# A change to a kernel

A Trainium2 kernel in raw Bass. Each change is traced through the code before it is run; then its result is given, and at the end why.

## The inputs

From the reference program:

~~~python
kernel_name = 'mk_cond_resid_d2_seqx_r2_8d4c5d'
~~~

The reference program's inputs, by name, type and shape:

~~~text
x: float32 [8, 1024, 512]
itok_BxS_0_999: int32 [8, 1024]
itok_BxS_0_4: int32 [8, 1024]
cond_512: float32 [8, 256]
cond_64: float32 [8, 64]
fside_Bx32_0: float32 [8, 32]
mask_BxS_ik0: int32 [8, 1024]
L0_cond_pw_g: float32 [500, 512]
L0_cond_pw_b: float32 [500, 512]
L0_cond_cp_g: float32 [5, 512]
L0_cond_cp_b: float32 [5, 512]
L0_cond_tm_g: float32 [5, 512]
L0_cond_tm_b: float32 [5, 512]
L0_cond_ms_g: float32 [3, 512]
L0_cond_ms_b: float32 [3, 512]
L0_cond_mem_W1: float32 [256, 512]
L0_cond_mem_b1: float32 [512]
L0_cond_mem_W2: float32 [512, 512]
L0_cond_mem_b2: float32 [512]
L0_cond_mem_g: float32 [512]
L0_cond_mem_be: float32 [512]
L0_cond_noi_W1: float32 [64, 512]
L0_cond_noi_b1: float32 [512]
L0_cond_noi_W2: float32 [512, 512]
L0_cond_noi_b2: float32 [512]
L0_cond_noi_g: float32 [512]
L0_cond_noi_be: float32 [512]
L0_cond_res_W1: float32 [32, 512]
L0_cond_res_b1: float32 [512]
L0_cond_res_W2: float32 [512, 512]
L0_cond_res_b2: float32 [512]
L0_cond_res_g: float32 [512]
L0_cond_res_be: float32 [512]
L0_cond_int_W1: float32 [3072, 512]
L0_cond_int_b1: float32 [512]
L0_cond_int_W2: float32 [512, 512]
L0_cond_int_b2: float32 [512]
L0_cond_int_g: float32 [512]
L0_cond_int_be: float32 [512]
L0_cond_aw: float32 [6]
L1_cond_weight: float32 [512, 512]
L1_cond_bias: float32 [512]
L1_cond_affine_w: float32 [512, 256]
L1_cond_affine_b: float32 [512]
~~~

## The kernel

This version passes the check below. Parts that the changes do not touch are left out, as marked.

~~~python
from contextlib import ExitStack
import concourse.bass as bass
from concourse import mybir
F32 = mybir.dt.float32
F32R = mybir.dt.float32r
I32 = mybir.dt.int32
U16 = mybir.dt.uint16
ALU = mybir.AluOpType
ACT = mybir.ActivationFunctionType
AX = mybir.AxisListType
P = 128
D = 512
C = D // P
BATCH, SEQ = 8, 1024
TOKENS = BATCH * SEQ
TILES = TOKENS // P
GROUP = 512
TPG = GROUP // P
GROUPS = TOKENS // GROUP
KINDS, SCALES = 5, 3
QUAD = 32
TROWS = 3 * QUAD
HALF = P // 2
EPS = 1e-5
DEMOD_EPS = 1e-8
CLAMP = 256.0
GAIN = 1.0 / 16.0
MAGIC = 1597463007.0
COL_G, COL_BE, COL_B2, COL_BIAS, COL_AFFB, COL_B1 = range(6)
GBUF, GCBUF = 3, 1
# ... lines 31 to 39 left out
def build(nc, x, x_turned, sel, idx_pw, idx_k, pw_table, cp_table, mlp_x, mem_w1, noi_res_w1, mlp_w2, mlp_rows, row_src,
          tab_src, int_w1, int_w2, cols_in, b2_row, aw, weight_t, affine_t, eye, sel_cmp, out):
    with ExitStack() as ctx:
        def sb(name, shape, dt=F32):
            return ctx.enter_context(nc.sbuf_tensor(name, shape, dt))
        def sem(name):
            return ctx.enter_context(nc.semaphore(name))
        wname = ("t", "s", "h", "x", "w2", "l1")
        rname = ("a", "b", "c")
        with ExitStack() as before:
            def early(name, shape):
                return before.enter_context(nc.sbuf_tensor(name, shape, F32))[:]
# ... lines 52 to 116 left out
        pre = ctx.enter_context(nc.psum_tensor("pre", [P, C, GROUP], F32))
        uy = ctx.enter_context(nc.psum_tensor("uy", [P, 2, GROUP], F32))
        turn = ctx.enter_context(nc.psum_tensor("turn", [P, 2, GROUP], F32))
# ... lines 120 to 150 left out
        v_done, rows_hi, rows_ready, b_used = sem("v_done"), sem("rows_hi"), sem("rows_ready"), sem("b_used")
        sq_added, sq_folded, sum_hi, sum_lo, var_read, root_ready = (
            sem(n) for n in ("sq_added", "sq_folded", "sum_hi", "sum_lo", "var_read", "root_ready"))
        t_raw, t_hi, t_lo, t_used = sem("t_raw"), sem("t_hi"), sem("t_lo"), sem("t_used")
        s_raw, s_hi, s_lo, s_used = sem("s_raw"), sem("s_hi"), sem("s_lo"), sem("s_used")
# ... lines 156 to 164 left out
        def after(eng, s, n):
            if n > 0:
                eng.wait_ge(s, n)
        def filled(eng, *use):
            eng.wait_ge(turn_filled, use_of[use] + 1)
            return turn[:, use_of[use] % 2, :]
        def u_use(i, o):
            return 8 * i + o - (C if i == GROUPS - 1 else 0)
        def y_use(i, o):
            return 8 * i + C + o + (C if i == GROUPS - 2 else 0)
        def y_place(i, o):
            return tmp["b"][:, o, :] if i == GROUPS - 2 else ug[:, o, :]
        def x1_ring(i):
            return "c" if i == GROUPS - 1 else "a"
# ... lines 179 to 188 left out
        def xt_tile(t):
            return x_stage[t] if t in x_stage else xt[:, t % 2, :]
        def xt_arrived(eng, t):
            if t in x_stage:
                eng.wait_ge(ld[f"x{t}"], 16)
            else:
                eng.wait_ge(xt_loaded[t % 2], 16 * (t // 2 + 1 - (t > 3)))
        def gb_slot(t):
            return t - (t > 3)
        def gb_tile(t):
            return gb_stage if t == 3 else gb[:, gb_slot(t) % GBUF]
        def gb_sem(t):
            return ld["gb3"] if t == 3 else gb_loaded[gb_slot(t) % GBUF]
        def gb_arrived(eng, t):
            eng.wait_ge(gb_sem(t), 16 if t == 3 else 16 * (gb_slot(t) // GBUF + 1))
        def gc_tile(t):
            return gc_stage[t] if t in gc_stage else gc[:, t % GCBUF, :]
        def gc_sem(t):
            return ld[f"gc{t}"] if t in gc_stage else gc_loaded[t % GCBUF]
        def gc_arrived(eng, t):
            eng.wait_ge(gc_sem(t), 16 if t < 3 else 16 * (t - 1))
        h_high = lo["c"][:].rearrange("p j (c t) -> p j c t", c=C)
        h_rest = hi["c"][:].rearrange("p j (c t) -> p j c t", c=C)
        def apart(t):
            return gb_tile(t)[:, 0, :].bitcast(U16)
        def turned(t):
            i, j = t // TPG, t % TPG
            place = whole["b"][:, j + 1, :] if j < 2 or (j == 2 and i > 1) else tmp["c"][:, j, :]
            return place.bitcast(U16)
        def turn_landed(eng, t):
            eng.wait_ge(halves_turned[t % TPG], 16 * (t // TPG))
        def xT_arrived(eng, i, c):
            eng.wait_ge(xT_loaded[i % 2][c], 16 * (i // 2 + 1))
# ... lines 222 to 225 left out
            def put(name, place, source):
                sp.dma_start(place, source).then_inc(ld[name], 16)
            def square(w):
                return w.rearrange("(c p) d -> p c d", p=P)
            def w1_part(k):
                return square(int_w1[k * D:(k + 1) * D, :])
            def put_part(n, k, part):
                some = C // len(w_loaded[n])
                sp.dma_start(raw_w[n][:, part * some:(part + 1) * some, :], w1_part(k)[:, part * some:(part + 1) * some, :]).then_inc(
                    w_loaded[n][part], 16)
            def load_xt(t):
                if t > 3:
                    sp.wait_ge(a1_done, t - 3 if t < 6 else t - 1)
                sp.dma_start(xt_tile(t), x[t * P:(t + 1) * P, :]).then_inc(xt_loaded[t % 2], 16)
            def load_xT(i, c):
                if i > 1:
                    sp.wait_ge(out_stored[c], 16 * (i - 1))
                sp.dma_start(xT[:, i % 2, c, :], x_turned[c * P:(c + 1) * P, i * GROUP:(i + 1) * GROUP]).then_inc(
                    xT_loaded[i % 2][c], 16)
            def load_sel(i):
                after(sp, rows_ready, i)
                sp.dma_start(sel_in[:], sel[:, i * GROUP:(i + 1) * GROUP]).then_inc(sel_loaded, 16)
            def store(i, c):
                sp.wait_ge(y_done, i * C + c + 1)
                sp.dma_start(out[c * P:(c + 1) * P, i * GROUP:(i + 1) * GROUP], xT[:, i % 2, c, :]).then_inc(out_stored[c], 16)
            def turn_tile(t):
                i, j = t // TPG, t % TPG
                sp.wait_ge(halves_apart, t - TPG + 1)
                if j < 2 or (j == 2 and i > 1):
                    sp.wait_ge(pre_ready, i * C)
                else:
                    sp.wait_ge(u_ready, i * C)
                sp.dma_start_transpose(turned(t).rearrange("p (g k) -> p g k", k=P), apart(t)).then_inc(halves_turned[j], 16)
            def turn_rows(i):
                sp.wait_ge(e_ready, (i + 1) * TPG)
                sp.wait_ge(x1_raw, (i - 1) * C)
                sp.dma_start_transpose(numbers_turned.rearrange("p (g k) -> p g k", k=P), numbers_apart).then_inc(rows_turned, 16)
# ... lines 263 to 340 left out
        def _(pool):
# ... lines 342 to 355 left out
            def gather_gc(t):
                if t > 2:
                    pool.wait_ge(q_done, 1 if t == 3 else t)
                pool.indirect_dma_start(gc_tile(t), None, cp_table,
                                        bass.IndirectOffsetOnAxis(k_ids[:, t:t + 1], 0)).then_inc(gc_sem(t), 16)
            def rstd_x(t):
                if t >= 4:
                    pool.wait_ge(a_done, t - 3)
                pool.wait_ge(x_var, t + 1)
                nc.gpsimd.tensor_tensor(stat[:, t % 4, 0:1], vex[:, t % 4, :], half[:], ALU.pow).then_inc(x_rstd, 1)
            def rstd_a(t):
                pool.wait_ge(a_var, t + 1)
                after(pool, gate_done, t - 1)
                nc.gpsimd.tensor_tensor(ra[:, t % 2, :], vea[:, t % 2, :], half[:], ALU.pow).then_inc(a_rstd, 1)
            def low_h_weights(c):
                pool.wait_ge(hi_done["h"], c + 1)
                nc.gpsimd.tensor_tensor(w_lo["h"][:, c, :], raw_w["h"][:, c, :], w_hi["h"][:, c, :].bitcast(F32),
                                        ALU.subtract).then_inc(lo_done["h"], 1)
# ... lines 374 to 408 left out
            for i in range(1, GROUPS):
                f = (i + 1) * TPG
                more = i + 1 < GROUPS
                gather_gb(f - 1)
                gather_gc(f - 1)
                rstd_a(f - 1)
                if more:
                    gather_gb(f)
                    gather_gb(f + 1)
# ... lines 418 to 431 left out
        def _(act):
            def put(name, place, source):
                act.dma_start(place, source).then_inc(ld[name], 16)
            def high(n, c, scale):
                act.wait_ge(w_loaded[n][c * len(w_loaded[n]) // C], 16)
                nc.scalar.activation(w_hi[n][:, c, :], raw_w[n][:, c, :], ACT.Copy, scale=scale).then_inc(hi_done[n], 1)
            def table_high(n):
                act.wait_ge(ld[f"tab_{n}"], 16)
                nc.scalar.activation(tab[n][:], tab_raw[n], ACT.Copy).then_inc(tab_hi[n], 1)
            def gate(t):
                act.wait_ge(q_done, t + 1)
                act.wait_ge(a_rstd, t + 1)
                nc.scalar.activation(gb_tile(t)[:, 1, :], gb_tile(t)[:, 0, :], ACT.Copy, scale=ra[:, t % 2, :]).then_inc(gate_done, 1)
            def split_t(i, c):
                act.wait_ge(t_raw, i * C + c + 1)
                nc.scalar.activation(hi["a"][:, c, :], tmp["a"][:, c, :], ACT.Copy).then_inc(t_hi, 1)
            def split_s(i, c):
                act.wait_ge(s_raw, i * C + c + 1)
                if i and 0 < c < 3 + (i > 1):
                    act.wait_ge(halves_joined, (i - 1) * TPG + c)
                nc.scalar.activation(hi["b"][:, c, :], tmp["b"][:, c, :], ACT.Copy).then_inc(s_hi, 1)
            def part_halves(t):
                act.wait_ge(gate_done, t + 1)
                nc.scalar.activation(apart(t).rearrange("p (s d) -> p s d", s=2), gb_tile(t)[:, 1, :].bitcast(U16).rearrange("p (d s) -> p s d", s=2),
                                     ACT.Copy).then_inc(halves_apart, 1)
            def join_halves(t):
                turn_landed(act, t)
                act.wait_ge(u_ready, t // TPG * C)
                nc.scalar.activation(whole["c"][:, t % TPG, :].bitcast(U16).rearrange("p (d s) -> p s d", s=2),
                                     turned(t).rearrange("p (s d) -> p s d", s=2), ACT.Copy).then_inc(halves_joined, 1)
            def split_h(i, j):
                if i == 0:
                    src = filled(act, "h", i, j)
                else:
                    act.wait_ge(halves_joined, (i - 1) * TPG + j + 1)
                    src = whole["c"][:, j, :]
                nc.scalar.activation(lo["c"][:, j, :], src, ACT.Copy).then_inc(h_hi, 1)
            def split_x(i, c):
                xT_arrived(act, i, c)
                act.wait_ge(s_used, i * C + c + 1)
                nc.scalar.activation(hi["b"][:, c, :], xT[:, i % 2, c, :], ACT.Copy).then_inc(x_hi, 1)
            def join_rows(i):
                act.wait_ge(rows_turned, 16 * (i - 1))
                src = numbers_turned[0:TROWS].rearrange("p (j s k) -> p j s k", j=TPG, s=2)
                nc.scalar.activation(numbers_apart[0:TROWS].rearrange("p (j k s) -> p j s k", j=TPG, s=2), src, ACT.Copy).then_inc(rows_joined, 1)
            def split_rows(i):
                act.wait_ge(v_done, i + 1)
                after(act, b_used, i)
                nc.scalar.activation(rows[0:TROWS, :], sel_in[:].bitcast(F32), ACT.Copy).then_inc(rows_hi, 1)
            def hidden(i, o):
                act.wait_ge(pre_ready, i * C + o + 1)
                act.wait_ge(h_used, (i + 1) * C)
                nc.scalar.activation(tmp["c"][:, o, :], pre[:, o, :], ACT.Silu, bias=biasc[:, o, i // 2:i // 2 + 1]).then_inc(hid_raw, 1)
                act.wait_ge(hid_raw, i * C + o + 1)
                nc.scalar.activation(hi["c"][:, o, :], tmp["c"][:, o, :], ACT.Copy).then_inc(hid_hi, 1)
            def u_out(i, o):
                act.wait_ge(u_ready, i * C + o + 1)
                if o < 3:
                    after(act, root_ready, i)
                else:
                    act.wait_ge(sq_added, 3 * i + 1)
                nc.scalar.activation(sq[o], uy[:, u_use(i, o) % 2, :], ACT.Square, bias=b2c[:, 0, o:o + 1]).then_inc(sq_done, 1)
                after(act, y_done, min(i - 1, GROUPS - 3) * C + o + 1)
                nc.scalar.activation(ug[:, o, :], uy[:, o % 2, :], ACT.Identity, bias=b2c[:, 1, o:o + 1],
                                     scale=cols[:, COL_G, o:o + 1]).then_inc(uy_read, 1)
            def split_sum(i):
                act.wait_ge(sq_folded, i + 1)
                nc.scalar.activation(sum_r[0:HALF, 0, :], sq0[0:HALF, :], ACT.Copy).then_inc(sum_hi, 1)
            def read_var(i):
                bank = filled(act, "var", i)
                nc.scalar.activation(sq[2], bank, ACT.Copy).then_inc(var_read, 1)
            def add_be(i, c):
                act.wait_ge(x_lo, i * C + c + 1)
                nc.scalar.activation(xT[:, i % 2, c, :], xT[:, i % 2, c, :], ACT.Identity, bias=cols[:, COL_BE, c:c + 1]).then_inc(xbe_done, 1)
            def split_x1(i, c):
                act.wait_ge(x1_raw, i * C + c + 1)
                if i + 1 < GROUPS:
                    act.wait_ge(t_used, (i + 1) * C + c + 1)
                else:
                    act.wait_ge(u_ready, GROUPS * C)
                nc.scalar.activation(hi[x1_ring(i)][:, c, :], xT[:, i % 2, c, :], ACT.Copy, scale=style[:, c, i // 2:i // 2 + 1]).then_inc(x1_hi, 1)
            def y_out(i, o):
                act.wait_ge(y_ready, i * C + o + 1)
                act.wait_ge(x1_raw, i * C + o + 1)
                if i == GROUPS - 2:
                    act.wait_ge(pre_ready, GROUPS * C)
                bank = pre[:, o, :] if i == GROUPS - 1 else uy[:, o % 2, :]
                nc.scalar.activation(y_place(i, o), bank, ACT.Identity, bias=cols[:, COL_BIAS, o:o + 1],
                                     scale=dcoef[:, o, i // 2:i // 2 + 1]).then_inc(uy_read, 1)
# ... lines 521 to 554 left out
            nc.scalar.activation(mh[TROWS:P, :], uy[TROWS:P, 0, :], ACT.Copy).then_inc(mlp_act, 1)
            split_s(0, 2)
            split_h(0, 0)
            high("s", 3, wsm[:, 5:6])
            act.wait_ge(mlp1_add, 1)
            nc.scalar.activation(mh[0:TROWS, :], mh[0:TROWS, :], ACT.Silu).then_inc(mlp_act, 1)
            gate(1)
            split_s(0, 3)
            split_h(0, 1)
            gate(2)
            act.wait_ge(w_loaded["h"][0], 16)
            nc.scalar.activation(raw_w["h"], raw_w["h"], ACT.Copy, scale=wsm[:, 0:1]).then_inc(h_scaled, 1)
            act.wait_ge(h_scaled, 1)
            split_h(0, 2)
            for c in range(C):
                high("h", c, 1.0)
            gate(3)
            act.wait_ge(ld["row"], 16)
            nc.scalar.activation(row_hi, row_raw.rearrange("p (n c r) -> p n c r", n=3, c=C), ACT.Copy).then_inc(row_hi_done, 1)
            split_h(0, 3)
            split_x(0, 0)
            split_x(0, 1)
            split_x(0, 2)
            split_x(0, 3)
            act.wait_ge(mlp2_mm, 1)
            act.wait_ge(ld["w_r"], 16)
            nc.scalar.activation(wsum, wr_in, ACT.Copy, scale=wsm[:, 4:5]).then_inc(wr_scaled, 1)
            act.wait_ge(wx_sum, 1)
            nc.scalar.activation(w_hi["x"][:], wsum, ACT.Copy).then_inc(hi_done["x"], 1)
            act.wait_ge(batch_mm, 1)
            nc.scalar.activation(mh[0:TROWS, :], uy[0:TROWS, 0, :], ACT.Copy).then_inc(batch_copied, 1)
            act.wait_ge(w2_mean, 1)
            act.wait_ge(lo_done["x"], 1)
            for c in range(C):
                nc.scalar.activation(w_hi["w2"][:, c, :], raw_w["w2"][:, c, :], ACT.Identity, bias=ssum[:, c:c + 1]).then_inc(hi_done["w2"], 1)
            act.wait_ge(table_mm, 1)
            nc.scalar.activation(brow_lo, uy[QUAD:2 * QUAD, 1, :], ACT.Copy).then_inc(low_copied, 1)
            gate(4)
            act.wait_ge(bias_ready, 1)
            hidden(0, 0)
            act.wait_ge(ld["w_l1"], 16)
            nc.scalar.activation(squares, raw_w["l1"], ACT.Square).then_inc(l1_sq, 1)
            hidden(0, 1)
            hidden(0, 2)
            filled(act, "batch")
            nc.scalar.activation(mh, filled(act, "dsum"), ACT.Copy).then_inc(dsum_copied, 1)
            for c in range(2):
                nc.scalar.activation(w_hi["l1"][:, c, :], raw_w["l1"][:, c, :], ACT.Copy).then_inc(hi_done["l1"], 1)
            hidden(0, 3)
            for c in range(2, C):
                nc.scalar.activation(w_hi["l1"][:, c, :], raw_w["l1"][:, c, :], ACT.Copy).then_inc(hi_done["l1"], 1)
            split_rows(1)
            gate(5)
            part_halves(4)
            act.wait_ge(b2_ready, 1)
            filled(act, "dcoef")
            u_out(0, 0)
            split_t(1, 0)
            u_out(0, 1)
            part_halves(5)
            add_be(0, 0)
            split_t(1, 1)
            add_be(0, 1)
            u_out(0, 2)
            for i in range(1, GROUPS):
                n, more = i + 1, i + 1 < GROUPS
                t = i * TPG
                u_out(i - 1, 3)
                split_t(i, 2)
                join_halves(t)
                split_t(i, 3)
                split_sum(i - 1)
                split_s(i, 0)
                if i == 1:
                    gate(t + 2)
                    part_halves(t + 2)
                split_h(i, 0)
                join_halves(t + 1)
                split_s(i, 1)
                read_var(i - 1)
                split_h(i, 1)
                if i == 1:
                    add_be(0, 2)
                else:
                    join_halves(t + 2)
                split_s(i, 2)
                gate(t + 3)
                part_halves(t + 3)
                if i == 1:
                    add_be(0, 3)
                    split_s(i, 3)
                    join_halves(t + 2)
                    split_h(i, 2)
                else:
                    split_h(i, 2)
                    split_s(i, 3)
                join_halves(t + 3)
                split_h(i, 3)
                for c in range(C):
                    split_x1(i - 1, c)
                for c in range(C):
                    split_x(i, c)
                if more:
                    y_out(i - 1, 0)
                add_be(i, 0)
                if more:
                    y_out(i - 1, 1)
                    gate(n * TPG)
                    y_out(i - 1, 2)
                    part_halves(n * TPG)
                    y_out(i - 1, 3)
                hidden(i, 0)
                if more:
                    gate(n * TPG + 1)
                    part_halves(n * TPG + 1)
                hidden(i, 1)
                add_be(i, 1)
                hidden(i, 2)
                if more:
                    join_rows(n)
                add_be(i, 2)
                hidden(i, 3)
                if more:
                    split_rows(n)
                u_out(i, 0)
                add_be(i, 3)
                if more:
                    gate(n * TPG + 2)
                u_out(i, 1)
                if more:
                    split_t(n, 0)
                    part_halves(n * TPG + 2)
                u_out(i, 2)
                if more:
                    split_t(n, 1)
            i = GROUPS - 1
            u_out(i, 3)
            y_out(i - 1, 0)
            y_out(i - 1, 1)
            split_x1(i, 0)
            split_x1(i, 1)
            y_out(i - 1, 2)
            split_x1(i, 2)
            y_out(i - 1, 3)
            split_x1(i, 3)
            for o in range(C):
                y_out(i, o)
        @block.vector
        def _(dve):
            steps = [0]
            def link(ins):
                steps[0] += 1
                ins.then_inc(step, 1)
                dve.wait_ge(step, steps[0])
            def low(n, c, scale):
                dve.wait_ge(hi_done[n], c + 1)
                nc.vector.scalar_tensor_tensor(out=w_lo[n][:, c, :], in0=raw_w[n][:, c, :], scalar=scale, in1=w_hi[n][:, c, :].bitcast(F32),
                                               op0=ALU.mult, op1=ALU.subtract).then_inc(lo_done[n], 1)
            def low_table(n):
                dve.wait_ge(tab_hi[n], 1)
                q = slice(QUAD, 2 * QUAD)
                nc.vector.tensor_tensor(tab[n][q, :], tab_raw[n][q, :], tab[n][q, :].bitcast(F32), ALU.subtract).then_inc(tab_ready[n], 1)
            def x_moment(t):
                xt_arrived(dve, t)
                link(nc.vector.bn_stats(raw6[:, 0, :], xt_tile(t)))
                link(nc.vector.bn_aggr(mvx[:, t % 4, :], raw6[:, 0, :]))
                nc.vector.tensor_scalar(vex[:, t % 4, :], mvx[:, t % 4, 1:2], EPS, None, ALU.add).then_inc(x_var, 1)
            def expand_stat(t):
                dve.wait_ge(x_rstd, t + 1)
                link(nc.vector.scalar_tensor_tensor(out=stat[:, t % 4, 1:2], in0=mvx[:, t % 4, 0:1], scalar=-1.0, in1=stat[:, t % 4, 0:1],
                                                    op0=ALU.mult, op1=ALU.mult))
                if TPG <= t < 3 * TPG:
                    dve.wait_ge(turn_filled, use_of["rows", t // TPG - 1] + 1)
                if t < 2 * TPG:
                    src = stat[:, t % 4, :].unsqueeze(1).unsqueeze(3).to_broadcast([P, 3, 4, 8])
                    nc.vector.tensor_copy(expand[:, t % 4], src).then_inc(e_ready, 1)
                else:
                    src = stat[:, t % 4, :].bitcast(U16).rearrange("p (q s) -> p s q", s=2)
                    src = src.unsqueeze(2).unsqueeze(4).to_broadcast([P, 2, 4, 4, 8])
                    place = numbers_apart[:, t % 4 * 2 * P:(t % 4 + 1) * 2 * P]
                    nc.vector.tensor_copy(place.rearrange("p (s n q k) -> p s n q k", s=2, n=4, q=4), src).then_inc(e_ready, 1)
            def first_norm(t):
                dve.wait_ge(x_rstd, t + 1)
                gb_arrived(dve, t)
                g, b = gb_tile(t)[:, 0, :], gb_tile(t)[:, 1, :]
                nc.vector.scalar_tensor_tensor(out=g, in0=xt_tile(t), scalar=mvx[:, t % 4, 0:1], in1=g,
                                               op0=ALU.subtract, op1=ALU.mult).then_inc(a1_done, 1)
                dve.wait_ge(a1_done, t + 1)
                nc.vector.scalar_tensor_tensor(out=g, in0=g, scalar=stat[:, t % 4, 0:1], in1=b,
                                               op0=ALU.mult, op1=ALU.add).then_inc(a_done, 1)
                dve.wait_ge(a_done, t + 1)
                link(nc.vector.bn_stats(raw6[:, 1, :], g))
                link(nc.vector.bn_aggr(mva[:, t % 2, :], raw6[:, 1, :]))
                after(dve, a_rstd, t - 1)
                nc.vector.tensor_scalar(vea[:, t % 2, :], mva[:, t % 2, 1:2], EPS, None, ALU.add).then_inc(a_var, 1)
            def second_norm(t):
                gc_arrived(dve, t)
                g = gb_tile(t)[:, 0, :]
                nc.vector.scalar_tensor_tensor(out=g, in0=g, scalar=mva[:, t % 2, 0:1], in1=gc_tile(t),
                                               op0=ALU.subtract, op1=ALU.mult).then_inc(q_done, 1)
            def pick_rows(i):
                if i < 2:
                    numbers = filled(dve, "rows", i)[0:TROWS, :]
                else:
                    dve.wait_ge(rows_joined, i - 1)
                    numbers = sq12[0:TROWS, 1, :]
                dve.wait_ge(sel_loaded, 16 * (i + 1))
                nc.vector.scalar_tensor_tensor(out=sel_in[:].bitcast(F32), in0=sel_in[:], scalar=cmp[:, 0:1], in1=numbers,
                                               op0=ALU.is_equal, op1=ALU.mult).then_inc(v_done, 1)
            def low_rows(i):
                dve.wait_ge(rows_hi, i + 1)
                q = slice(2 * QUAD, TROWS)
                nc.vector.tensor_tensor(rows[q, :], sel_in[q, :].bitcast(F32), rows[q, :].bitcast(F32), ALU.subtract).then_inc(rows_ready, 1)
            def make_t(i, c):
                bank = filled(dve, "gt", i, c)
                xT_arrived(dve, i, c)
                if i == 0:
                    dve.wait_ge(vmat_ready, 1)
                elif i == 1:
                    dve.wait_ge(t_used, C)
                else:
                    dve.wait_ge(y_ready, (i - 1) * C)
                nc.vector.tensor_tensor(tmp["a"][:, c, :], bank, xT[:, i % 2, c, :], ALU.mult).then_inc(t_raw, 1)
            def low_t(i, c):
                dve.wait_ge(t_hi, i * C + c + 1)
                nc.vector.tensor_tensor(lo["a"][:, c, :], tmp["a"][:, c, :], hi["a"][:, c, :].bitcast(F32), ALU.subtract).then_inc(t_lo, 1)
            def make_s(i, c):
                bank = filled(dve, "gs", i, c)
                xT_arrived(dve, i, c)
                after(dve, pre_ready, i * C)
                nc.vector.tensor_tensor(tmp["b"][:, c, :], bank, xT[:, i % 2, c, :], ALU.mult).then_inc(s_raw, 1)
            def low_s(i, c):
                dve.wait_ge(s_hi, i * C + c + 1)
                nc.vector.tensor_tensor(lo["b"][:, c, :], tmp["b"][:, c, :], hi["b"][:, c, :].bitcast(F32), ALU.subtract).then_inc(s_lo, 1)
            def low_h(i, j):
                src = filled(dve, "h", i, j) if i == 0 else whole["c"][:, j, :]
                dve.wait_ge(h_hi, i * TPG + j + 1)
                nc.vector.tensor_tensor(hi["c"][:, j, :], src, lo["c"][:, j, :].bitcast(F32), ALU.subtract).then_inc(h_lo, 1)
            def low_x(i, c):
                dve.wait_ge(x_hi, i * C + c + 1)
                nc.vector.tensor_tensor(lo["b"][:, c, :], xT[:, i % 2, c, :], hi["b"][:, c, :].bitcast(F32), ALU.subtract).then_inc(x_lo, 1)
            def low_hid(i, o):
                dve.wait_ge(hid_hi, i * C + o + 1)
                nc.vector.tensor_tensor(lo["c"][:, o, :], tmp["c"][:, o, :], hi["c"][:, o, :].bitcast(F32), ALU.subtract).then_inc(hid_lo, 1)
            def add_square(i, k):
                dve.wait_ge(sq_done, i * C + k + 1)
                after(dve, sq_added, 3 * i + k - 1)
                if k < 3:
                    nc.vector.tensor_tensor(sq0[:], sq0[:], sq[k], ALU.add).then_inc(sq_added, 1)
                else:
                    nc.vector.scalar_tensor_tensor(out=sq0[:], in0=sq[k], scalar=C * EPS, in1=sq0[:],
                                                   op0=ALU.add, op1=ALU.add).then_inc(sq_added, 1)
            def fold_sum(i):
                dve.wait_ge(sq_added, 3 * i + 3)
                nc.vector.tensor_tensor(sq0[0:HALF, :], sq0[0:HALF, :], sq0[HALF:P, :], ALU.add).then_inc(sq_folded, 1)
            def low_sum(i):
                dve.wait_ge(sum_hi, i + 1)
                nc.vector.tensor_tensor(sum_r[HALF:P, 0, :], sq0[0:HALF, :], sum_r[0:HALF, 0, :].bitcast(F32), ALU.subtract).then_inc(sum_lo, 1)
            def begin_root(v, y, h):
                link(nc.vector.tensor_scalar(y.bitcast(I32), v.bitcast(I32), -0.5, MAGIC, ALU.mult, ALU.add))
                link(nc.vector.tensor_tensor(h, y, y, ALU.mult))
                link(nc.vector.tensor_tensor(h, v, h, ALU.mult))
                link(nc.vector.scalar_tensor_tensor(out=h, in0=h, scalar=-10.0 / 3.0, in1=h, op0=ALU.add, op1=ALU.mult))
            def end_root(v, y, h):
                link(nc.vector.scalar_tensor_tensor(out=y, in0=h, scalar=5.0, in1=y, op0=ALU.add, op1=ALU.mult))
                link(nc.vector.tensor_tensor(h, y, y, ALU.mult))
                link(nc.vector.scalar_tensor_tensor(out=h, in0=h, scalar=-27.0 / 1024.0, in1=v, op0=ALU.mult, op1=ALU.mult))
                return nc.vector.scalar_tensor_tensor(out=y, in0=h, scalar=9.0 / 16.0, in1=y, op0=ALU.add, op1=ALU.mult)
            def find_root(i, between):
                dve.wait_ge(var_read, i + 1)
                begin_root(sq[2], root[:], sq0[:])
                between()
                end_root(sq[2], root[:], sq0[:]).then_inc(root_ready, 1)
            def make_x1(i, c):
                dve.wait_ge(uy_read, u_use(i, c) + 1)
                if i + 1 < GROUPS:
                    dve.wait_ge(root_ready, i + 1)
                    rstd = root[:]
                else:
                    rstd = filled(dve, "root", i)
                link(nc.vector.tensor_tensor(ug[:, c, :], ug[:, c, :], rstd, ALU.mult))
                dve.wait_ge(xbe_done, i * C + c + 1)
                nc.vector.tensor_tensor(xT[:, i % 2, c, :], ug[:, c, :], xT[:, i % 2, c, :], ALU.add).then_inc(x1_raw, 1)
            def low_x1(i, c):
                dve.wait_ge(x1_hi, i * C + c + 1)
                nc.vector.scalar_tensor_tensor(out=lo[x1_ring(i)][:, c, :], in0=xT[:, i % 2, c, :], scalar=style[:, c, i // 2:i // 2 + 1],
                                               in1=hi[x1_ring(i)][:, c, :].bitcast(F32), op0=ALU.mult, op1=ALU.subtract).then_inc(x1_lo, 1)
            def all_x1(i):
                make_x1(i, 0)
                make_x1(i, 1)
                low_x1(i, 0)
                make_x1(i, 2)
                low_x1(i, 1)
                make_x1(i, 3)
                low_x1(i, 2)
                low_x1(i, 3)
            def finish(i, o):
                dve.wait_ge(uy_read, y_use(i, o) + 1)
                place = y_place(i, o)
                link(nc.vector.tensor_scalar(place, place, CLAMP, -CLAMP, ALU.min, ALU.max))
                nc.vector.tensor_tensor(xT[:, i % 2, o, :], place, xT[:, i % 2, o, :], ALU.add).then_inc(y_done, 1)
            nc.vector.memset(tmp["a"][:, 0, 0:2], 1.0 / D).then_inc(vmat_set, 1)
            link(nc.vector.memset(stat[:, :, 2:3], 1.0))
            link(nc.vector.memset(stat[:, :, 3:4], 0.0))
            x_moment(0)
            x_moment(1)
            expand_stat(0)
            x_moment(2)
            expand_stat(1)
            dve.wait_ge(ld["aw"], 16)
            link(nc.vector.tensor_reduce(soft[:, 2, 1:2], soft[:, 0, :], AX.X, ALU.max))
            nc.vector.tensor_scalar(soft[:, 2, 0:1], soft[:, 2, 1:2], -1.0, None, ALU.mult).then_inc(aw_max, 1)
            x_moment(3)
            expand_stat(2)
            dve.wait_ge(aw_exp, 1)
            link(nc.vector.tensor_reduce(soft[:, 2, 2:3], soft[:, 1, :], AX.X, ALU.add))
            nc.vector.reciprocal(soft[:, 2, 3:4], soft[:, 2, 2:3]).then_inc(aw_ready, 1)
            expand_stat(3)
            dve.wait_ge(aw_ready, 1)
            nc.vector.tensor_scalar(wsm, soft[:, 1, :], soft[:, 2, 3:4], None, ALU.mult).then_inc(aw_ready, 1)
            dve.wait_ge(ld["cmp"], 16)
            pick_rows(0)
            low_table("t")
            low_rows(0)
            dve.wait_ge(aw_ready, 2)
            make_t(0, 0)
            make_t(0, 1)
            low("t", 0, wsm[:, 1:2])
            low_t(0, 0)
            make_t(0, 2)
            low("t", 1, wsm[:, 1:2])
            low_t(0, 1)
            low_table("s")
            make_t(0, 3)
            low("t", 2, wsm[:, 1:2])
            low_t(0, 2)
            low("t", 3, wsm[:, 1:2])
            low_t(0, 3)
            make_s(0, 0)
            first_norm(0)
            make_s(0, 1)
            low("s", 0, wsm[:, 5:6])
            low_s(0, 0)
            second_norm(0)
            make_s(0, 2)
            low("s", 1, wsm[:, 5:6])
            low_s(0, 1)
            first_norm(1)
            dve.wait_ge(mlp1_mm, 1)
            dve.wait_ge(ld["mrows"], 16)
            nc.vector.tensor_tensor(mh[0:TROWS, :], uy[0:TROWS, 0, :], mrows[:, 0, :], ALU.add).then_inc(mlp1_add, 1)
            second_norm(1)
            low_h(0, 0)
            low("s", 2, wsm[:, 5:6])
            low_s(0, 2)
            first_norm(2)
            make_s(0, 3)
            low("s", 3, wsm[:, 5:6])
            low_s(0, 3)
            second_norm(2)
            bank = filled(dve, "mlp_h").rearrange("p (c r) -> p c r", c=C)
            nc.vector.tensor_copy(mhT, bank[:, :, 0:TROWS]).then_inc(mlp_hT, 1)
            dve.wait_ge(ld["cols"], 16)
            nc.vector.scalar_tensor_tensor(out=style[:], in0=bank[:, :, TROWS:TROWS + BATCH], scalar=GAIN,
                                           in1=cols[:, COL_AFFB, :].unsqueeze(2).to_broadcast([P, C, BATCH]),
                                           op0=ALU.mult, op1=ALU.add).then_inc(style_ready, 1)
            low_h(0, 1)
            first_norm(3)
            second_norm(3)
            low_h(0, 2)
            low_h(0, 3)
            dve.wait_ge(style_ready, 1)
            style4 = style[:].unsqueeze(2).to_broadcast([P, C, 4, BATCH])
            nc.vector.tensor_tensor(sstyle.rearrange("p c (r b) -> p c r b", b=BATCH), style4, style4, ALU.mult).then_inc(style_ready, 1)
            dve.wait_ge(mlp2_mm, 1)
            link(nc.vector.tensor_tensor(mh[0:TROWS, :], uy[0:TROWS, 0, :], mrows[:, 1, :], ALU.add))
            link(nc.vector.bn_stats(raw6[0:TROWS, 2, :], mh[0:TROWS, :]))
            link(nc.vector.bn_aggr(crow[0:TROWS, 0:2], raw6[0:TROWS, 2, :]))
            nc.vector.tensor_scalar(crow[0:TROWS, 2:3], crow[0:TROWS, 1:2], EPS, None, ALU.add).then_inc(c_var, 1)
            for c in range(C):
                low_x(0, c)
            dve.wait_ge(c_rs, 1)
            link(nc.vector.tensor_scalar(mh[0:TROWS, :], mh[0:TROWS, :], crow[0:TROWS, 0:1], crow[0:TROWS, 3:4], ALU.subtract, ALU.mult))
            link(nc.vector.tensor_tensor(mh[0:TROWS, :], mh[0:TROWS, :], mrows[:, 2, :], ALU.mult))
            nc.vector.tensor_tensor(mh[0:TROWS, :], mh[0:TROWS, :], mrows[:, 3, :], ALU.add).then_inc(c_ready, 1)
            dve.wait_ge(wr_scaled, 1)
            dve.wait_ge(ld["w_m"], 16)
            link(nc.vector.scalar_tensor_tensor(out=wsum.rearrange(flat), in0=wm_in.rearrange(flat), scalar=wsm[:, 2:3],
                                                in1=wsum.rearrange(flat), op0=ALU.mult, op1=ALU.add))
            bank = filled(dve, "mlp_c")
            for m in range(3):
                quad = slice(QUAD * m, QUAD * (m + 1))
                src = bank[:, 0:C * TROWS].rearrange("p (c r) -> p c r", c=C)[:, :, quad]
                nc.vector.tensor_scalar(mhT[:, :, quad], src, wsm[:, 2 + m:3 + m], None, ALU.mult).then_inc(cT_ready, 1)
            x_moment(4)
            dve.wait_ge(ld["w_n"], 16)
            nc.vector.scalar_tensor_tensor(out=wsum.rearrange(flat), in0=wn_in.rearrange(flat), scalar=wsm[:, 3:4],
                                           in1=wsum.rearrange(flat), op0=ALU.mult, op1=ALU.add).then_inc(wx_sum, 1)
            dve.wait_ge(ld["w_w2"], 16)
            link(nc.vector.tensor_reduce(ssum[:], raw_w["w2"], AX.X, ALU.add))
            nc.vector.tensor_scalar(ssum[:], ssum[:], -1.0 / D, None, ALU.mult).then_inc(w2_mean, 1)
            x_moment(5)
            expand_stat(4)
            expand_stat(5)
            dve.wait_ge(batch_mm, 1)
            dve.wait_ge(hi_done["x"], 1)
            nc.vector.tensor_tensor(w_lo["x"][:].rearrange(flat), wsum.rearrange(flat), w_hi["x"][:].bitcast(F32).rearrange(flat),
                                    ALU.subtract).then_inc(lo_done["x"], 1)
            first_norm(4)
            second_norm(4)
            dve.wait_ge(table_mm, 1)
            dve.wait_ge(low_copied, 1)
            link(nc.vector.tensor_tensor(brow, uy[0:QUAD, 1, :], brow_lo, ALU.add))
            link(nc.vector.tensor_copy(tab["b"][0:QUAD, :], brow))
            link(nc.vector.tensor_copy(tab["b"][2 * QUAD:TROWS, :], brow))
            nc.vector.tensor_tensor(tab["b"][QUAD:2 * QUAD, :], brow, tab["b"][0:QUAD, :].bitcast(F32), ALU.subtract).then_inc(tab_ready["b"], 1)
            bank = filled(dve, "batch")
            nc.vector.tensor_tensor(biasc[:], bank[:, 0:C * QUAD].rearrange("p (c r) -> p c r", c=C)[:, :, 0:BATCH],
                                    cols[:, COL_B1, :].unsqueeze(2).to_broadcast([P, C, BATCH]), ALU.add).then_inc(bias_ready, 1)
            first_norm(5)
            second_norm(5)
            x_moment(6)
            x_moment(7)
            expand_stat(6)
            for c in range(C):
                dve.wait_ge(hi_done["w2"], c + 1)
                nc.vector.scalar_tensor_tensor(out=w_lo["w2"][:, c, :], in0=raw_w["w2"][:, c, :], scalar=ssum[:, c:c + 1],
                                               in1=w_hi["w2"][:, c, :].bitcast(F32), op0=ALU.add, op1=ALU.subtract).then_inc(lo_done["w2"], 1)
            expand_stat(7)
            dve.wait_ge(ld["b2"], 16)
            link(nc.vector.bn_stats(raw6[:, 2, :], b2_in))
            link(nc.vector.bn_aggr(bmv[:], raw6[:, 2, :]))
            link(nc.vector.tensor_scalar(b2c[:, 0, :], cols[:, COL_B2, :], bmv[:, 0:1], None, ALU.subtract))
            nc.vector.tensor_tensor(b2c[:, 1, :], b2c[:, 0, :], cols[:, COL_G, :], ALU.mult).then_inc(b2_ready, 1)
            low_hid(0, 0)
            low_hid(0, 1)
            low_hid(0, 2)
            pick_rows(1)
            low_hid(0, 3)
            low_rows(1)
            bank = filled(dve, "dcoef")
            nc.vector.tensor_scalar(small[:, 1], bank[:, 0:C * QUAD].rearrange("p (c r) -> p c r", c=C)[:, :, 0:BATCH], DEMOD_EPS, None,
                                    ALU.add).then_inc(dco_in, 1)
            make_t(1, 0)
            low("l1", 0, 1.0)
            low_t(1, 0)
            low("l1", 1, 1.0)
            add_square(0, 1)
            make_t(1, 1)
            low("l1", 2, 1.0)
            low_t(1, 1)
            first_norm(6)
            second_norm(6)
            add_square(0, 2)
            make_t(1, 2)
            low("l1", 3, 1.0)
            for i in range(1, GROUPS):
                n, more = i + 1, i + 1 < GROUPS
                f = n * TPG
                low_t(i, 2)
                add_square(i - 1, 3)
                fold_sum(i - 1)
                make_t(i, 3)
                make_s(i, 0)
                low_sum(i - 1)
                low_t(i, 3)
                low_s(i, 0)
                make_s(i, 1)
                first_norm(f - 1)
                low_s(i, 1)
                low_h(i, 0)
                make_s(i, 2)
                second_norm(f - 1)
                low_h(i, 1)
                make_s(i, 3)
                if i > 1:
                    low_h(i, 2)
                low_s(i, 2)
                low_s(i, 3)
                if i == 1:
                    dve.wait_ge(dco_in, 1)
                    begin_root(small[:, 1], dcoef[:], small[:, 0])
                    link(end_root(small[:, 1], dcoef[:], small[:, 0]))
                    low_h(i, 2)
                if more:
                    x_moment(f)
                find_root(i - 1, lambda: low_h(i, 3))
                all_x1(i - 1)
                for c in range(C):
                    low_x(i, c)
                if more:
                    x_moment(f + 1)
                    expand_stat(f)
                    expand_stat(f + 1)
                    first_norm(f)
                    finish(i - 1, 0)
                    second_norm(f)
                    first_norm(f + 1)
                    x_moment(f + 2)
                    finish(i - 1, 1)
                    second_norm(f + 1)
                    x_moment(f + 3)
                    expand_stat(f + 2)
                    expand_stat(f + 3)
                    finish(i - 1, 2)
                    finish(i - 1, 3)
                low_hid(i, 0)
                low_hid(i, 1)
                if more:
                    pick_rows(n)
                low_hid(i, 2)
                low_hid(i, 3)
                if more:
                    low_rows(n)
                    first_norm(f + 2)
                    make_t(n, 0)
                    second_norm(f + 2)
                    low_t(n, 0)
                add_square(i, 1)
                if more:
                    make_t(n, 1)
                    low_t(n, 1)
                add_square(i, 2)
                if more:
                    make_t(n, 2)
            i = GROUPS - 1
            add_square(i, 3)
            bank = filled(dve, "var", i)
            nc.vector.tensor_copy(last_var, bank[:, 0:TPG]).then_inc(var_read, 1)
            finish(i - 1, 0)
            dve.wait_ge(last_rstd, 1)
            nc.vector.scalar_tensor_tensor(out=last_diag, in0=ident.unsqueeze(1).to_broadcast([P, TPG, P]), scalar=float(D),
                                           in1=last_root.unsqueeze(2).to_broadcast([P, TPG, P]), op0=ALU.mult,
                                           op1=ALU.mult).then_inc(last_scaled, 1)
            all_x1(i)
            for o in range(1, C):
                finish(i - 1, o)
            for o in range(C):
                finish(i, o)
        @block.tensor
        def _(pe):
            place = [0]
            def fill(*use):
                k = place[0]
                assert uses[k] == use, (uses[k], use)
                place[0] += 1
                if k >= 2:
                    pe.wait_ge(*last_read(uses[k - 2]))
                return turn[:, k % 2, :]
            def transposes(bank, src, rows_in, width):
                for c in range(C):
                    last = pe.transpose(bank[:, c * width:c * width + rows_in], src[:, c * P:(c + 1) * P], ident[0:rows_in, 0:rows_in])
                last.then_inc(turn_filled, 1)
            def rows_in(i):
                bank = fill("rows", i)
                for j in range(TPG):
                    pe.wait_ge(e_ready, i * TPG + j + 1)
                    src = expand[:, j].rearrange("p q s k -> p (q s k)")
                    last = pe.transpose(bank[0:TROWS, j * P:(j + 1) * P], src, ident)
                last.then_inc(turn_filled, 1)
            def gain(which, i, c):
                bank = fill("g" + which, i, c)
                pe.wait_ge(rows_ready, i + 1)
                if i == 0:
                    pe.wait_ge(tab_ready[which], 1)
                pe.matmul(bank, tab[which][:, c * P:(c + 1) * P], rows[:], start=True, stop=True).then_inc(turn_filled, 1)
            def turn_h(i, j):
                bank = fill("h", i, j)
                t = i * TPG + j
                pe.wait_ge(gate_done, t + 1)
                transposes(bank, gb_tile(t)[:, 1, :], P, P)
            def variance(i):
                bank = fill("var", i)
                pe.wait_ge(sum_lo, i + 1)
                pe.matmul(bank, vmat[:, 0:1].to_broadcast([P, P]), sum_r[:, 0, :], start=True, stop=True).then_inc(turn_filled, 1)
            def by_chunk(n, i, c, high, rest, hi_sem, hi_n, lo_sem, lo_n, used, first=False):
                if i == 0:
                    pe.wait_ge(hi_done[n], c + 1)
                pe.wait_ge(hi_sem, hi_n)
                for o in range(C):
                    if first:
                        after(pe, hid_raw, (i - 1) * C + o + 1)
                    pe.matmul(pre[:, o, :], w_hi[n][:, c, o * P:(o + 1) * P], high, start=first, stop=False)
                if i == 0:
                    pe.wait_ge(lo_done[n], c + 1)
                for o in range(C):
                    pe.matmul(pre[:, o, :], w_lo[n][:, c, o * P:(o + 1) * P], high, start=False, stop=False)
                pe.wait_ge(lo_sem, lo_n)
                for o in range(C):
                    last = pe.matmul(pre[:, o, :], w_hi[n][:, c, o * P:(o + 1) * P], rest, start=False, stop=False)
                last.then_inc(used, 1)
            def unit_t(i, c):
                by_chunk("t", i, c, hi["a"][:, c, :], lo["a"][:, c, :], t_hi, i * C + c + 1, t_lo, i * C + c + 1, t_used, first=c == 0)
            def unit_s(i, c):
                by_chunk("s", i, c, hi["b"][:, c, :], lo["b"][:, c, :], s_hi, i * C + c + 1, s_lo, i * C + c + 1, s_used)
            def unit_h(i, c):
                by_chunk("h", i, c, h_high[:, :, c, :], h_rest[:, :, c, :], h_hi, (i + 1) * TPG, h_lo, (i + 1) * TPG, h_used)
            def offsets(i):
                for o in range(C):
                    last = pe.matmul(pre[:, o, :], tab["b"][:, o * P:(o + 1) * P], rows[:], start=False, stop=False)
                last.then_inc(b_used, 1)
            def first_offsets():
                pe.wait_ge(tab_ready["b"], 1)
                for o in range(C):
                    last = pe.matmul(pre[:, o, :], tab["b"][:, o * P:(o + 1) * P], rows[:], start=False, stop=o < 2)
                    if o < 2:
                        last.then_inc(pre_ready, 1)
                last.then_inc(b_used, 1)
            def unit_x(i, o):
                if i == 0 and o == 0:
                    pe.wait_ge(lo_done["x"], 1)
                cut = slice(o * P, (o + 1) * P)
                for c in range(C):
                    pe.wait_ge(x_lo, i * C + c + 1)
                    pe.matmul(pre[:, o, :], w_hi["x"][:, c, cut], hi["b"][:, c, :], start=False, stop=False)
                    pe.matmul(pre[:, o, :], w_lo["x"][:, c, cut], hi["b"][:, c, :], start=False, stop=False)
                    last = pe.matmul(pre[:, o, :], w_hi["x"][:, c, cut], lo["b"][:, c, :], start=False, stop=c == C - 1 and (i > 0 or o > 1))
                if i or o > 1:
                    last.then_inc(pre_ready, 1)
            def uy_bank(k):
                if k < 2:
                    pe.wait_ge(*((batch_copied, 1), (tab_ready["b"], 1))[k])
                else:
                    pe.wait_ge(uy_read, k - 1)
                return uy[:, k % 2, :]
            def unit_u(i, o):
                if i == 0 and o == 0:
                    pe.wait_ge(lo_done["w2"], C)
                cut = slice(o * P, (o + 1) * P)
                bank = uy_bank(u_use(i, o))
                for c in range(C):
                    pe.wait_ge(hid_hi, i * C + c + 1)
                    pe.matmul(bank, w_hi["w2"][:, c, cut], hi["c"][:, c, :], start=c == 0, stop=False)
                    pe.matmul(bank, w_lo["w2"][:, c, cut], hi["c"][:, c, :], start=False, stop=False)
                    pe.wait_ge(hid_lo, i * C + c + 1)
                    last = pe.matmul(bank, w_hi["w2"][:, c, cut], lo["c"][:, c, :], start=False, stop=c == C - 1)
                last.then_inc(u_ready, 1)
            def unit_y(i, o):
                if i == 0 and o == 0:
                    pe.wait_ge(lo_done["l1"], C)
                cut = slice(o * P, (o + 1) * P)
                bank = uy_bank(y_use(i, o))
                for c in range(C):
                    pe.wait_ge(x1_hi, i * C + c + 1)
                    pe.matmul(bank, w_hi["l1"][:, c, cut], hi["a"][:, c, :], start=c == 0, stop=False)
                    pe.matmul(bank, w_lo["l1"][:, c, cut], hi["a"][:, c, :], start=False, stop=False)
                    pe.wait_ge(x1_lo, i * C + c + 1)
                    last = pe.matmul(bank, w_hi["l1"][:, c, cut], lo["a"][:, c, :], start=False, stop=c == C - 1)
                last.then_inc(y_ready, 1)
            def last_variance():
                bank = fill("var", GROUPS - 1)
                pe.wait_ge(sq_added, 3 * GROUPS)
                for j in range(TPG):
                    last = pe.matmul(bank[:, j:j + 1], sq0[:, j * P:(j + 1) * P], vmat[:, 0:1].bitcast(F32), start=True, stop=True)
                last.then_inc(turn_filled, 1)
            def spread_root():
                bank = fill("root", GROUPS - 1)
                pe.wait_ge(last_scaled, 1)
                pe.matmul(bank, vmat[:, 0:1].bitcast(F32).to_broadcast([P, P]), last_diag.rearrange("p j t -> p (j t)"),
                          start=True, stop=True).then_inc(turn_filled, 1)
# ... lines 1215 to 1264 left out
            def batch_cols():
                bank = fill("batch")
                pe.wait_ge(batch_copied, 1)
                for o in range(C):
                    last = pe.matmul(bank[:, o * QUAD:(o + 1) * QUAD], mh[0:TROWS, o * P:(o + 1) * P], fold[0:TROWS, :], start=True, stop=True)
                last.then_inc(turn_filled, 1)
            def demod_rows():
                bank = fill("dsum")
                pe.wait_ge(l1_sq, 1)
                pe.wait_ge(style_ready, 2)
                for c in range(C):
                    last = pe.matmul(bank[QUAD * c:QUAD * (c + 1), :], sstyle[:, c, :], squares[:, c, :], start=True, stop=True)
                last.then_inc(turn_filled, 1)
            def demod_cols():
                bank = fill("dcoef")
                pe.wait_ge(dsum_copied, 1)
                for o in range(C):
                    last = pe.matmul(bank[:, o * QUAD:(o + 1) * QUAD], mh[:, o * P:(o + 1) * P], fold, start=True, stop=True)
                last.then_inc(turn_filled, 1)
# ... lines 1284 to 1330 left out
            for i in range(1, GROUPS):
                n, more = i + 1, i + 1 < GROUPS
                unit_t(i, 0)
                gain("t", i, 3)
# ... lines 1335 to 1345 left out
                for c in range(C):
                    unit_h(i, c)
                if more:
                    for o in range(C):
                        unit_y(i - 1, o)
                for o in range(C):
                    unit_x(i, o)
                for o in range(C):
                    unit_u(i, o)
                    if more and o > 0:
                        gain("t", n, o - 1)
            i = GROUPS - 1
# ... lines 1358 to 1366 left out
def kernel(**inputs):
# ... lines 1368 to 1373 left out
    def by_tile(ids):
        return ids.reshape(TILES, P).T
    def by_feature(row):
        return row.reshape(C, P).T
# ... lines 1378 to 1402 left out
    arrays = {
# ... lines 1404 to 1421 left out
        "eye": np.concatenate([np.eye(P, dtype=f32), np.tile(np.eye(QUAD, dtype=f32), (C, 1))], 1), "sel_cmp": cmp,
# ... lines 1423 to 1425 left out
    args = [nc.dram_tensor(k, v.shape, mybir.dt.from_np(v.dtype), kind="ExternalInput").ap() for k, v in arrays.items()]
    args.append(nc.dram_tensor("out_turned", (D, TOKENS), F32, kind="ExternalOutput").ap())
# ... lines 1428 to 1431 left out
~~~

## The check

Each version is built for the chip and then run in the instruction-level simulator with its race detector on. The run must end, and the outputs must be finite and agree with the reference within bounds. A version can fail by a data race, a semaphore race, a deadlock, NaN or inf, wrong values, a read of memory that it has not written, or a refusal by the build. The simulator fills memory that was never written with NaN and refuses most reads of bytes that still belong to an earlier tile. The race detector takes semaphore waits and drains, with what follows from them, as order. Queue order serves between TensorE's matmuls and transposes, except in the row-tile case below; on another engine it does not order a compute instruction's write after an earlier compute instruction's read, whatever the distance. It also counts as data races, when nothing orders them, two engines on one PSUM bank and 32-partition quadrant, reads included; two matmuls from different row tiles of one tiling mode into one bank and quadrant; and two Pool instructions in which different Q7 cores both read or both write the same 16 partitions, the cores being counted from each operand's start partition. A wait on an engine's compute instruction covers its earlier compute instructions. Most reads of SBUF or PSUM bytes last written under another tensor's name are refused, padding included.

## Change 1, to the kernel above

~~~diff
--- before.py
+++ after.py
@@ -672,16 +672,15 @@
                 hidden(i, 2)
                 if more:
                     join_rows(n)
+                hidden(i, 3)
                 add_be(i, 2)
-                hidden(i, 3)
                 if more:
                     split_rows(n)
                 u_out(i, 0)
                 add_be(i, 3)
+                u_out(i, 1)
                 if more:
                     gate(n * TPG + 2)
-                u_out(i, 1)
-                if more:
                     split_t(n, 0)
                     part_halves(n * TPG + 2)
                 u_out(i, 2)
@@ -1012,13 +1011,13 @@
                 n, more = i + 1, i + 1 < GROUPS
                 f = n * TPG
                 low_t(i, 2)
+                make_t(i, 3)
+                make_s(i, 0)
                 add_square(i - 1, 3)
                 fold_sum(i - 1)
-                make_t(i, 3)
-                make_s(i, 0)
-                low_sum(i - 1)
                 low_t(i, 3)
                 low_s(i, 0)
+                low_sum(i - 1)
                 make_s(i, 1)
                 first_norm(f - 1)
                 low_s(i, 1)
@@ -1060,11 +1059,10 @@
                     finish(i - 1, 3)
                 low_hid(i, 0)
                 low_hid(i, 1)
-                if more:
-                    pick_rows(n)
                 low_hid(i, 2)
                 low_hid(i, 3)
                 if more:
+                    pick_rows(n)
                     low_rows(n)
                     first_norm(f + 2)
                     make_t(n, 0)
@@ -1074,9 +1072,9 @@
                 if more:
                     make_t(n, 1)
                     low_t(n, 1)
-                add_square(i, 2)
                 if more:
                     make_t(n, 2)
+                add_square(i, 2)
             i = GROUPS - 1
             add_square(i, 3)
             bank = filled(dve, "var", i)
~~~

### Trace

1. The hunks, in order:
- ACT: `hidden(i, 3)` (`pre` bank 3, `tmp["c"]`, `hi["c"]`, `hid_raw`, `hid_hi`) moves before `add_be(i, 2)` (`xT`, `xbe_done`).
- ACT: `u_out(i, 1)` (`uy` bank 1, `sq[1]`, `ug`, `sq_done`, `uy_read`) moves before `gate(n * TPG + 2)`.
- DVE: `make_t(i, 3)` and `make_s(i, 0)` move before `add_square(i - 1, 3)` and `fold_sum(i - 1)`. `low_sum(i - 1)` moves behind `low_t(i, 3)` and `low_s(i, 0)`.
- DVE: `pick_rows(n)` (`sel_in`, `sq12`, `v_done`) moves behind `low_hid(i, 2)` and `low_hid(i, 3)`.
- DVE: `make_t(n, 2)` moves before `add_square(i, 2)`.
Each queue keeps the order within each semaphore's own increments.

2. Does `hidden(i, 3)` lose an order that `add_be(i, 2)` gave? It waits `pre_ready >= 4i+4` and `h_used >= 4i+4`. `unit_x(i, 3)` waits every `x_lo` of the group, so the `x_lo` wait of `add_be` is implied. `tmp["c"]` and `xT` are different tensors. `add_be` keeps its own `x_lo` wait against `low_x`. No loss.

3. `u_out(i, 1)` no longer follows gate's `q_done` wait. It reads `uy` bank 1 after `u_ready >= 4i+2`. It writes `sq[1]` after `root_ready >= i`, and DVE issues that increment after all adds of group i-1. It writes `ug[:, 1]` after `y_done`: at i=1 the count is 2, meaning `finish(0, 1)`. At i=63 (64 groups assumed only from 8192/512, i.e. i=15) the recount is GROUPS=16, last i=15, with count 13*4+2=54, unchanged. The correct last trip is therefore 15.

4. Could `sq[1]` or `sq[2]` overlay the transposed rows? Their definitions are left out, but `pick_rows` reads `sq12[0:TROWS, 1, :]`. `split_rows(n)` waits `v_done >= n+1` and still stands before `u_out(i, 0)`. `pick_rows(n)` itself waits `rows_joined`, so both the join's read and the pick's read finish before any `u_out(i, ...)` write. This closes on `act.wait_ge(v_done, i + 1)`.

5. Does the later `pick_rows(n)` close a cycle? DVE now needs `hid_hi >= 4i+4` first. ACT issues `join_rows(n)`, `hidden(i, 3)`, `add_be(i, 2)`, then `split_rows(n)`, so `hidden(i, 3)` does not wait for `v_done`. PE's `unit_x(i, 3)` uses rows of group i only. The next `gain("t", n, 0)` comes after `unit_u(i, 1)`, and its `rows_ready` wait follows DVE's finished `low_hid`. No cycle. For i=15 no pick exists.

6. Gate and PE: `unit_u(i, 1)` has k=8i+1 and waits `uy_read >= 8i`, supplied by `y_out(i-1, 3)`. At i=1 this is 8. For i=15, `u_use` is 116+o; k=117 waits 116, and earlier reads total 116 (14 groups of 8 plus four u reads of group 14). So `u_out(i, 1)` can run without the gate. The gate then needs `q_done` from `second_norm(f + 2)`, which DVE issues after `make_t(n, 0)`. That needs `unit_u(i, 1)` and the gain. DVE's first need of a later ACT item is `low_t(n, 0)`, after `second_norm`. Clear.

7. `make_t(n, 2)` before `add_square(i, 2)`: its bank is filled after `unit_u(i, 3)`, k=8i+3, wait `uy_read >= 8i+2`, met by `u_out(i, 0)` and `u_out(i, 1)`. Does anything there need `sq_added = 3i+2`? `u_out(i, 3)` waits only `3i+1`, which is `add_square(i, 1)`, issued earlier. The turn slot needs `make_t(n, 0)`, already issued. Its `tmp["a"]` waits (`y_ready >= 4i`) remain. Clear.

8. Top of the trip, i=1: `low_t(1, 2)` waits `split_t(1, 2)`, which follows `u_out(0, 3)` on ACT, so the order formerly given by `sq_done >= 4` already holds. `make_t(1, 3)` and `make_s(1, 0)` need gains. Some PE lines (1335 to 1345) and `bank_uses` are left out. Both makes preceded `low_sum` before, so their fills cannot need `sum_lo`. Could they need `sq_added` or `sq_folded`? The printed waiters outside DVE are `u_out` (met), `split_sum` and `last_variance`; no printed gain does.

9. Late `low_sum(0)`: `low_s(1, 0)` needs `split_s(1, 0)`, behind `split_sum(0)` on ACT. `split_sum(0)` waits `sq_folded >= 1`, and `fold_sum(0)` is issued before `low_t(1, 3)`. `split_t(1, 3)` needs `make_t(1, 3)`, issued first. Neither needs `variance(0)`. `low_sum` still precedes `make_s(1, 1)`, so a variance fill before that gain would be served. `read_var(0)` is behind `split_s(1, 1)`, and its DVE partner `make_s(1, 1)` follows `low_sum`. Clear.

10. `sq0` between fold and `low_sum`: the new neighbours write `lo["a"]` and `lo["b"]`. The next `sq0` writer, `begin_root`, waits `var_read`, behind `sum_lo`. The square chain keeps `after(dve, sq_added, 3 * i + k - 1)`. Middle trip i=7 gives the same counts shifted by group.

11. No fault is found. The riskiest access is `u_out(i, 1)` writing `sq[1]` without the preceding gate; `after(act, root_ready, i)` and `split_rows`' `v_done` wait close it. The remaining doubt is the hidden PE sequence. The forecast is a pass.

Verdict before the run: it passes the check (chance of passing: 88 in 100).

### Result

The version failed with a data race.

~~~text
RaceCondition: Serialization hazard (Vector (DVE) instruction with SBUF inputs in different quadrants then Vector (DVE) read through the second SBUF read interface): the earlier instruction is DVE instruction #181 and engine DVE is only synchronized with DVE instructions through #180 when the current instruction issues; the earlier instruction's two SBUF tensor inputs start in different quadrants (groups of 32 partitions), the current one has two SBUF tensor inputs or may run in a two-port perf mode (trn2: and reads a quadrant of the earlier one's second input), and the engine does not wait until it is empty before any instruction after the earlier one, the current one included: it can hang.
Earlier instruction:
I-4505 : DVE TensorTensor wait:S[sq_added]>=3 out=[dt.float32@sq0_set:[[512, 64], [1, 512]]] in=[dt.float32@sq0_set:[[512, 64], [1, 512]], dt.float32@sq0_set+32768:[[512, 64], [1, 512]]] op=AluOpType.add  update:S[sq_folded]++1
Current instruction:
I-4507 : DVE TensorTensor wait:S[t_hi]>=8 out=[dt.float32r@lo_a_set+1536:[[2048, 128], [1, 512]]] in=[dt.float32@tmp_a_set+1536:[[2048, 128], [1, 512]], dt.float32@hi_a_set+1536:[[2048, 128], [1, 512]]] op=AluOpType.subtract  update:S[t_lo]++1
~~~

## Trying a fix

The message pairs DVE #181, `fold_sum`, with `low_t(i, 3)`. The fold's SBUF inputs, `sq0[0:HALF, :]` and `sq0[HALF:P, :]`, start at partitions 0 and 64, so in different quadrants. `low_t` reads two SBUF tensors over all partitions, including the quadrant of the fold's second input, and its `t_hi >= 8` wait (i=1) does not cover the fold. Before the change two makes with one PSUM input each followed the fold, then `low_sum`, whose `sum_hi` wait covers it through `split_sum`'s `sq_folded` wait. Moving `low_sum` behind `low_t` and `low_s`, together with moving `make_t(i, 3)` before the fold, exposed the fold. A repair must make DVE wait for the fold before `low_t`. `fold_sum(i - 1)` brings `sq_folded` to i; waiting for that count there keeps every move. No other printed Vector call has this slip.

~~~diff
--- before.py
+++ after.py
@@ -1016,4 +1016,5 @@
                 add_square(i - 1, 3)
                 fold_sum(i - 1)
+                dve.wait_ge(sq_folded, i)
                 low_t(i, 3)
                 low_s(i, 0)
~~~

The wait for `sq_folded >= i` finishes the fold before `low_t(i, 3)` issues, on all fifteen trips. It cannot deadlock: the fold is already issued and needs only `sq_added >= 3i`. The next `sq_folded` increment is ordered after this wait, so the count stays safe for `split_sum` too. The remaining risk is another fault hidden behind this first message, chiefly in the left-out PE order or in the moved ACT calls; the printed waits appear to cover those. Chance of passing: 90 in 100.

The patched version passed the check.

The run confirms that waiting for `sq_folded` clears the hazard and that the change's moves pass together; it tests no hunk alone, and no chip ran the patched version. It cures the fault and keeps every move of the change. "A repair must make DVE wait for the fold" is too strong: `low_t(i, 3)` moved before the fold would also serve (not run), since the `s_hi` wait of `low_s(i, 0)` covers the fold through `split_sum` on ACT. `low_sum` put back before `low_t`, a drain or a held instruction between them would make DVE wait for the fold in another way.

## Why change 1 failed

The deciding rule is in the message and in the Trainium skill's page on VectorE, "Two Vector instructions with no wait between them": on trn2 the pair counts unless a wait on the first, an explicit drain or a held instruction intervenes. Nothing holds `low_t`: its inputs and its output start in quadrant 0, as the fold's first input and output do, and the fold has no pointer scalar. `low_sum`'s wait protected these lines before. By that page a chip can hang too (not run).

The trace in hindsight. Step 10 stopped short. "The new neighbours write `lo["a"]` and `lo["b"]`" is true, but the step compared addresses only and never asked what each DVE instruction reads, or from which start partition. Step 9 had the pair in hand, "`fold_sum(0)` is issued before `low_t(1, 3)`", and closed with "Clear" after testing only for deadlock.

With `make_t(i, 3)` now issued before the fold, the ACT order `split_t(i, 3)` then `split_sum(i - 1)` shows that the wait on `t_hi` says nothing of the fold. The trace passed the move of `low_sum` without listing what its wait on `sum_hi` covered.

Step 3 named i = 63 and then corrected it to 15; its count of 54 holds. The counts in steps 6 and 7 also hold. Step 5 says that `unit_x(i, 3)` "uses rows of group i only", but the printed `unit_x` reads no `rows`; its finding of no cycle does not depend on that. The forecast of a pass rested on semaphore counts, deadlock and buffer overlap.

To carry over. When a change reorders VectorE work around an instruction whose two SBUF inputs start in different quadrants, look at each later one with two SBUF tensor inputs or a two-port mode. Where, on trn2, what it reads through the second SBUF read interface shares a quadrant with the first one's second input, check that a wait covering the first, a drain or a held instruction comes between them, or that the later one is itself held.
